# A change to a kernel

A Trainium2 kernel in raw Bass. Each change is traced through the code before it is run; then its result is given, and at the end why.

## The inputs

From the reference program:

~~~python
kernel_name = 'mk_early_fusion_d1_tok_img256_r4_36b31c'
~~~

The reference program's inputs, by name, type and shape:

~~~text
x: float32 [64, 64, 64, 64]
txt: float32 [64, 128, 64]
L0_tok_ln_q_w: float32 [64]
L0_tok_ln_q_b: float32 [64]
L0_tok_Wq: float32 [64, 64]
L0_tok_ln_kv_w: float32 [64]
L0_tok_ln_kv_b: float32 [64]
L0_tok_Wkv: float32 [128, 64]
L0_tok_proj_w: float32 [64, 64]
L0_tok_proj_b: float32 [64]
L0_attn_gamma: float32 [64]
L0_attn_beta: float32 [64]
L0_attn_Wq: float32 [64, 256]
L0_attn_Wk: float32 [64, 256]
L0_attn_Wv: float32 [64, 256]
L0_attn_Wg: float32 [64, 256]
L0_attn_bg: float32 [256]
L0_attn_Wo: float32 [256, 64]
L0_attn_bo: float32 [64]
L0_ffn_route_id: int32 [64]
L0_ffn_Wi: float32 [128, 64]
L0_ffn_bi: float32 [128]
L0_ffn_Wr: float32 [2, 16, 128, 128]
L0_ffn_br: float32 [2, 16, 128]
L0_ffn_Ws: float32 [2, 1, 128, 128]
L0_ffn_bs: float32 [2, 1, 128]
L0_ffn_Wo: float32 [64, 128]
L0_ffn_bo: float32 [64]
~~~

## The kernel

This version passes the check below. Parts that the changes do not touch are left out, as marked.

~~~python
from contextlib import ExitStack
import numpy as np
import concourse.bass as bass
from concourse import mybir
ALU = mybir.AluOpType
ACT = mybir.ActivationFunctionType
AX = mybir.AxisListType.X
F32 = mybir.dt.float32
F16 = mybir.dt.float16
I32 = mybir.dt.int32
NEWTON = 3
ROOT_STEPS = 3 * NEWTON + 1
P = 128
EPS = 1e-5
def wait(eng, semaphore, value):
    if isinstance(value, int) and value <= 0:
        return
    eng.wait_ge(semaphore, value)
def spread(ap, axis, count):
    ap = ap.unsqueeze(axis)
# ... lines 21 to 36 stand in the diff
    def sb(self, name, shape, dtype=F32):
        return self.stack.enter_context(self.nc.sbuf_tensor(self.prefix + name, shape, dtype))
    def ps(self, name, shape, dtype=F32):
        return self.stack.enter_context(self.nc.psum_tensor(self.prefix + name, shape, dtype))
    def sem(self, name):
        return self.stack.enter_context(self.nc.semaphore(self.prefix + name))
def setup_weights(nc, m, w, k):
    with ExitStack() as stack:
        t = Memory(nc, stack)
        C = 64
        wkv = t.sb("wkv", [P, C])
        wv = t.sb("wv", [C, C])
        wq2 = t.sb("wq2", [C, 2, C])
        proj2 = t.sb("proj2", [C, 2, C])
        kvw_row = t.sb("kvw_row", [P, C])
        kvb_row = t.sb("kvb_row", [C, C])
        wkv_sum = t.sb("wkv_sum", [P, 1])
        wkv2 = t.sb("wkv2", [P, 2, C])
        wvb = t.sb("wvb", [C, C])
        vbias = t.sb("vbias", [C, 1])
        ones = t.sb("ones", [C, P])
        vbias_cols = t.sb("vbias_cols", [C, P])
        projT = t.sb("projT", [C, C])
        projb_row = t.sb("projb_row", [P, C])
        qkvg = t.sb("qkvg", [P, 4, 256])
        qkvg_s = t.sb("qkvg_s", [P, 1024])
        wr = t.sb("wr", [P, 32, P])
        ws = t.sb("ws", [P, 2, P])
        brs = t.sb("brs", [32, P])
        bss = t.sb("bss", [32, P])
        wi = t.sb("wi", [P, 2, C])
        wi_s = t.sb("wi_s", [P, P])
        wo_nat = t.sb("wo_nat", [C, P])
        bank = [t.ps(f"sbank{i}", [P, 512]) for i in range(2)]
        loaded, zeroed, made = t.sem("loaded"), t.sem("zeroed"), t.sem("made")
        vec, product, moved = t.sem("vec"), t.sem("product"), t.sem("moved")
        n_loads = [0]
        with nc.Block() as block:
            @block.sync
            def _(sp):
                def load(dst, src):
                    sp.dma_start(dst, src).then_inc(loaded, 16)
                    n_loads[0] += 16
                load(wkv[:], w["tok_Wkv"])
                load(wv[:], w["tok_Wkv"][C:2 * C, :])
                for d in range(2):
                    load(wq2[:, d, :], w["tok_Wq"])
                    load(proj2[:, d, :], w["tok_proj_w"])
                    load(k.lnq_w[d * C:(d + 1) * C, :], w["tok_ln_q_w"].unsqueeze(1))
                    load(k.lnq_b[d * C:(d + 1) * C, :], w["tok_ln_q_b"].unsqueeze(1))
                    for n, name in enumerate(("attn_Wq", "attn_Wk", "attn_Wv", "attn_Wg")):
                        load(qkvg[d * C:(d + 1) * C, n, :], w[name])
                    load(wi[:, d, :], w["ffn_Wi"])
                load(kvw_row[:], w["tok_ln_kv_w"].partition_broadcast(P))
# ... lines 91 to 108 left out
            def _(pool):
# ... lines 110 to 120 left out
            def _(dve):
                def step(instruction):
                    steps[0] += 1
                    instruction.then_inc(vec, 1)
                    dve.wait_ge(vec, steps[0])
                dve.wait_ge(loaded, n_loads[0])
                dve.wait_ge(made, 2)
                for img in range(2):
                    step(dve.memset(k.centre[64 * img:64 * img + 64, 64 * img:64 * img + 64], -1.0 / C))
                step(dve.tensor_tensor(k.centre[:], k.centre[:], k.ident[:], ALU.add))
                step(dve.tensor_reduce(k.parity[:], k.ident[:].rearrange("p (t a) -> p a t", a=2), AX, ALU.add))
                step(dve.tensor_tensor(wkv[:], wkv[:], kvw_row[:], ALU.mult))
                step(dve.tensor_reduce(wkv_sum[:], wkv[:], AX, ALU.add))
                step(dve.tensor_scalar(wkv_sum[:], wkv_sum[:], -1.0 / C, None, ALU.mult))
                for d in range(2):
                    step(dve.tensor_scalar(wkv2[:, d, :], wkv[:], wkv_sum[:, 0:1], None, ALU.add))
                step(dve.tensor_tensor(wvb[:], wv[:], kvb_row[:], ALU.mult))
                step(dve.tensor_reduce(vbias[:], wvb[:], AX, ALU.add))
                step(dve.tensor_scalar(vbias_cols[:], ones[:], vbias[:, 0:1], None, ALU.mult))
                step(dve.tensor_scalar(qkvg_s[:], qkvg[:].rearrange("p a b -> p (a b)"), 64.0, None, ALU.mult))
# ... lines 141 to 145 left out
                for hi, lo, whole in split:
                    step(dve.tensor_copy(hi, whole))
                    step(dve.tensor_tensor(lo, whole, hi, ALU.subtract))
                for n in range(2):
                    step(dve.tensor_tensor(ws[:, n, :], ws[:, n, :], k.ident[:], ALU.add))
                    for e in range(16):
                        step(dve.tensor_tensor(wr[:, 16 * n + e, :], wr[:, 16 * n + e, :], ws[:, n, :], ALU.add))
                step(dve.tensor_tensor(brs[:], brs[:], bss[:], ALU.add))
                def copy(n, dst, src, scale=1.0):
                    dve.wait_ge(product, n + 1)
                    dve.tensor_scalar(dst, src, scale, None, ALU.mult).then_inc(moved, 1)
                def halves(n, dst, src_of, scale=1.0):
                    dve.wait_ge(product, n + 1)
                    dve.tensor_scalar(dst[0:64, 0:64], src_of(0), scale, None, ALU.mult)
                    dve.tensor_scalar(dst[64:128, 64:128], src_of(1), scale, None, ALU.mult).then_inc(moved, 1)
# ... lines 161 to 170 left out
                for half in range(2):
                    last = dve.tensor_tensor(k.tok_const[:, 64 * half:64 * half + 64], bank[0][:, 0:64],
                                             projb_row[:], ALU.add)
                last.then_inc(moved, 1)
                dve.wait_ge(product, 6)
                dve.tensor_scalar(wi_s[:], bank[1][:, 0:128], 64.0, None, ALU.mult).then_inc(moved, 1)
                dve.wait_ge(moved, 6)
                step(dve.tensor_copy(k.wi_hi[:], wi_s[:]))
                step(dve.tensor_tensor(k.wi_lo[:], wi_s[:], k.wi_hi[:], ALU.subtract))
# ... lines 180 to 184 left out
            def _(pe):
# ... lines 186 to 205 left out
def local_attention(nc, x, k):
    PAIRS, RING = 32, 4
    ROOTING = ROOT_STEPS + 1
    with ExitStack() as stack:
# ... lines 210 to 213 left out
        squares, var = t.sb("squares", [P, 34, 2]), t.sb("var", [P, 68])
        mean_sq = t.sb("mean_sq", [P, 4, 64])
        root, half_sq = t.sb("root", [P, 68]), t.sb("half_sq", [P, 68])
        rstd = [t.sb(f"rstd{i}", [P, 34, 2]) for i in range(2)]
# ... lines 218 to 236 left out
        feat_part, feat_done, x_turned, squared = t.sem("feat_part"), t.sem("feat_done"), t.sem("x_turned"), t.sem("squared")
        feat_turned, feat_ready, feat_squared = t.sem("feat_turned"), t.sem("feat_ready"), t.sem("feat_squared")
        rooting, rstd_ready = t.sem("rooting"), t.sem("rstd_ready")
# ... lines 240 to 247 left out
        def over_pairs(eng, first, body, tail):
# ... lines 249 to 251 left out
            with eng.Fori(1, PAIRS // RING - 1) as g:
                for slot in range(RING):
                    body(g * RING + slot, slot)
            for slot in range(RING):
                body(PAIRS - RING + slot, slot)
            tail()
        def known(r, least, most):
            return not isinstance(r, int) or least <= r <= most
        with nc.Block() as block:
            @block.sync
            def _(sp):
                def load(r, slot):
                    if known(r, RING, PAIRS):
# ... lines 265 to 276 left out
            def _(pool):
                def features(r, slot, half):
# ... lines 279 to 282 left out
                    pool.tensor_tensor(f1[:], xp[:, 0, :], xp[:, 1, :], ALU.add).then_inc(feat_part, 1)
                    for i in (2, 3):
                        pool.wait_ge(feat_part, 4 * u + i - 1)
                        pool.tensor_tensor(f1[:], f1[:], xp[:, i, :], ALU.add).then_inc(feat_part, 1)
                    pool.wait_ge(feat_part, 4 * u + 3)
                    f = f1[:].rearrange("p (t j) -> p t j", j=4)
                    pool.tensor_tensor(f2[:], f[:, :, 0:2], f[:, :, 2:4], ALU.add).then_inc(feat_part, 1)
                    pool.wait_ge(feat_part, 4 * u + 4)
                    wait(pool, feat_turned, r - 1)
                    pool.tensor_tensor(feat_ch[slot % 2][:, half, :], f2[:, :, 0], f2[:, :, 1], ALU.add).then_inc(feat_done, 1)
                def sum_pixels(u, par):
                    wait(pool, wv_done, 4 * u + 4)
                    w = wv[par]
                    for n, half in enumerate((8, 4, 2)):
                        pool.tensor_tensor(w[:, 0:half], w[:, 0:half], w[:, half:2 * half], ALU.add).then_inc(agg_part, 1)
                        pool.wait_ge(agg_part, 3 * u + n + 1)
                    wait(pool, agg_n_ready, u - 1)
                    pool.tensor_tensor(agg[par][:], w[:, 0], w[:, 1], ALU.add).then_inc(agg_ready, 1)
                def first():
                    for r in range(2):
                        for half in range(2):
                            features(r, r, half)
                def body(r, slot):
                    more = known(r, 0, PAIRS - 3)
                    if more:
                        features(r + 2, (slot + 2) % RING, 0)
                    if known(r, 1, PAIRS):
                        sum_pixels(2 * r - 1, 1)
                    if more:
                        features(r + 2, (slot + 2) % RING, 1)
                    sum_pixels(2 * r, 0)
                over_pairs(pool, first, body, lambda: sum_pixels(2 * PAIRS - 1, 1))
            @block.scalar
            def _(act):
                def copy(dst, src, after, count, done, scale=1.0):
                    act.wait_ge(after, count)
                    act.activation(dst, src, ACT.Copy, scale=scale).then_inc(done, 1)
                def square_pixels(r, half, i):
                    step = 8 * r + 4 * half + i
                    act.wait_ge(x_turned, step + 1)
                    if half == 0 and i == 0:
                        wait(act, rooting, ROOTING * (r - 1) + 1)
                    for j in range(4):
                        for img in range(2):
                            group = 16 * half + 4 * i + j
                            act.activation(x_bank[i % 2][:, j, img], x_bank[i % 2][:, j, img], ACT.Square,
                                           accum_out=squares[:, group, img:img + 1]).then_inc(squared, 1)
                def patch_means(r, slot):
                    wait(act, feat_c_ready, r - 1)
                    copy(feat[slot % 2][:], q_bank[:, 0:256], feat_turned, r + 1, feat_ready, 1.0 / 16)
                    wait(act, feat_squared, 4 * r)
                    for n in range(4):
                        act.activation(mean_sq[:, n], q_bank[:, 256 + 64 * n:320 + 64 * n], ACT.Square, scale=1.0 / 16,
                                       accum_out=squares[:, 32 + n // 2, n % 2:n % 2 + 1]).then_inc(feat_squared, 1)
                def affine_means(r):
                    act.wait_ge(q_turned, r + 1)
                    act.activation(q_hatT[:], q_bank[:, 0:256], ACT.Identity, bias=k.lnq_b[:, 0:1],
                                   scale=k.lnq_w[:, 0:1]).then_inc(q_hatT_ready, 1)
                def move_queries(r, slot):
                    wait(act, kq_done, 8 * (r - 2) + 8)
                    copy(q[slot % 2][:].rearrange("p a b -> p (a b)"), q_bank[:, 256:512], q_mm, r + 1, q_ready)
                def exponential(u, par):
                    act.wait_ge(shifted, u + 1)
                    act.activation(expo[par][:], logit[par][:], ACT.Exp).then_inc(exp_ready, 1)
                def turned(u):
                    copy(aggT[:], a_bank[:, 0:128], agg_turned, u + 1, aggT_ready)
                def first():
                    for half in range(2):
# ... lines 351 to 375 stand in the diff
                    turned(2 * PAIRS - 1)
                over_pairs(act, first, body, tail)
            @block.tensor
            def _(pe):
                def turn_pixels(r, slot, half, i):
                    step = 8 * r + 4 * half + i
                    if half == 0 and i == 0:
                        loaded(pe, r, slot)
                    wait(pe, squared, 8 * step - 8)
                    pixels = x_pair[slot][:, i, 512 * half:512 * half + 512].rearrange("p (t j) -> p j t", j=4)
                    for j in range(4):
                        last = pe.matmul(x_bank[i % 2][:, j].rearrange("p m c -> p (m c)"), pixels[:, j, :], k.centre[:],
                                         start=True, stop=True)
                    last.then_inc(x_turned, 1)
                def prepare_a(r, slot):
                    pe.wait_ge(feat_done, 2 * r + 2)
                    wait(pe, q_ready, r)
                    for half in range(2):
                        pe.transpose(q_bank[:, P * half:P * half + P], feat_ch[slot % 2][:, half, :], k.ident[:])
                    for half in range(2):
                        last = pe.matmul(q_bank[:, 256 + P * half:256 + P * half + P], feat_ch[slot % 2][:, half, :],
                                         k.centre[:], start=True, stop=True)
                    last.then_inc(feat_turned, 1)
                def prepare_b(r, slot):
                    pe.wait_ge(q_hat_ready, r + 1)
                    for half in range(2):
                        last = pe.transpose(q_bank[:, P * half:P * half + P],
                                            q_hat[:, P * half:P * half + P], k.ident[:])
                    last.then_inc(q_turned, 1)
                def queries(r, slot):
                    pe.wait_ge(q_hatT_ready, r + 1)
                    for half in range(2):
                        last = pe.matmul(q_bank[:, 256 + P * half:256 + P * half + P], q_hatT[:, P * half:P * half + P],
                                         k.w_q[:], start=True, stop=True)
                    last.then_inc(q_mm, 1)
                def project_pixels(u, slot, half, i, banks, weights, done, used):
                    wait(pe, used, 4 * u + i - 1)
                    pixels = x_pair[slot][:, i, 512 * half:512 * half + 512].rearrange("p (t j) -> p j t", j=4)
                    for j in range(4):
                        last = pe.matmul(banks[i % 2][:, j, :], pixels[:, j, :], weights[:], start=True, stop=True)
                    last.then_inc(done, 1)
                def keys(u, slot, half, i):
                    project_pixels(u, slot, half, i, k_bank, k.w_k, k_mm, kq_done)
                def values(u, slot, half, i):
                    project_pixels(u, slot, half, i, v_bank, k.w_v, v_mm, wv_done)
                def turn(u):
                    pe.wait_ge(agg_n_ready, u + 1)
                    wait(pe, h_ready, u)
                    pe.transpose(a_bank[:, 0:P], agg_n[:], k.ident[:]).then_inc(agg_turned, 1)
                def project(u):
                    pe.wait_ge(aggT_ready, u + 1)
                    pe.matmul(a_bank[:, P:2 * P], aggT[:], k.w_proj[:], start=True, stop=True).then_inc(proj_mm, 1)
                def first():
                    for half in range(2):
# ... lines 430 to 435 stand in the diff
                    for half in range(2):
# ... lines 437 to 448 stand in the diff
                        if before:
                            turn(u - 2)
                        if more and half == 0:
# ... lines 452 to 457 stand in the diff
                    for u in (2 * PAIRS - 2, 2 * PAIRS - 1):
                        turn(u)
                        project(u)
# ... lines 461 to 481 stand in the diff
                    dve.scalar_tensor_tensor(out=q_hat[:].rearrange(view, g=4), in0=q_bank[:, 256:512].rearrange(view, g=4),
                                             scalar=1.0 / 16, in1=spread(rstd[slot % 2][:, 32:34].rearrange("p g m -> p (g m)"), 2, 64),
                                             op0=ALU.mult, op1=ALU.mult).then_inc(q_hat_ready, 1)
                def residual(r, slot):
                    wait(dve, h_ready, 2 * (r - 2) + 2)
                    dve.wait_ge(feat_ready, r + 1)
                    dve.tensor_tensor(feat_c[slot % 2][:].rearrange("p (f m) -> p f m", f=2),
                                      feat[slot % 2][:].rearrange("p (f m) -> p f m", f=2),
                                      spread(k.tok_const[:], 1, 2), ALU.add).then_inc(feat_c_ready, 1)
                def score(u, r, slot, half, i):
                    dve.wait_ge(k_mm, 4 * u + i + 1)
                    dve.tensor_tensor(kq[:, 4 * i:4 * i + 4, :], k_bank[i % 2][:],
                                      spread(q[slot % 2][:, half, :], 1, 4), ALU.mult).then_inc(kq_done, 1)
                def sum_scores(u, half):
                    dve.wait_ge(kq_done, 4 * u + 4)
                    wait(dve, exp_ready, u - 1)
                    dve.tensor_reduce(logit[half][:], kq[:].rearrange("p n (h d) -> p (n h) d", d=8), AX, ALU.add).then_inc(logits_raw, 1)
                def shift(u, r, slot, par):
                    half = par
                    dve.wait_ge(logits_raw, u + 1)
                    dve.wait_ge(rstd_ready, r + 1)
                    rs = rstd[slot % 2][:, 16 * half:16 * half + 16].rearrange("p g m -> p (g m)")
                    dve.tensor_tensor(logit[par][:].rearrange("p (a h) -> p a h", h=8),
                                      logit[par][:].rearrange("p (a h) -> p a h", h=8),
                                      spread(rs, 2, 8), ALU.mult).then_inc(logits_ready, 1)
                    dve.wait_ge(logits_ready, u + 1)
                    dve.tensor_reduce(top[:], logit[par][:].rearrange("p (n g) -> p g n", g=16), AX, ALU.max).then_inc(top_ready, 1)
                    dve.wait_ge(top_ready, u + 1)
                    dve.tensor_tensor(logit[par][:].rearrange("p (n g) -> p n g", g=16),
                                      logit[par][:].rearrange("p (n g) -> p n g", g=16),
                                      spread(top[:], 1, 16), ALU.subtract).then_inc(shifted, 1)
                def weights(u, slot, half):
                    dve.wait_ge(exp_ready, u + 1)
                    wait(dve, wv_done, 4 * u)
                    rs = rstd[slot % 2][:, 16 * half:16 * half + 16].rearrange("p g m -> p (g m)")
                    dve.tensor_tensor(weight[:].rearrange("p (a h) -> p a h", h=8),
                                      expo[half][:].rearrange("p (a h) -> p a h", h=8),
                                      spread(rs, 2, 8), ALU.mult).then_inc(weight_ready, 1)
                    dve.tensor_reduce(denom[:], expo[half][:].rearrange("p (n g) -> p g n", g=16), AX, ALU.add).then_inc(denom_ready, 1)
                    dve.wait_ge(denom_ready, u + 1)
                    dve.reciprocal(inv[half][:], denom[:]).then_inc(inv_ready, 1)
                    dve.wait_ge(weight_ready, u + 1)
                    wait(dve, agg_ready, u - 1)
                def weigh(u, half, i):
                    dve.wait_ge(v_mm, 4 * u + i + 1)
                    dve.tensor_tensor(wv[half][:, 4 * i:4 * i + 4, :].rearrange("p n (h d) -> p (n h) d", d=8),
                                      v_bank[i % 2][:].rearrange("p n (h d) -> p (n h) d", d=8),
                                      spread(weight[:, 64 * i:64 * i + 64], 2, 8), ALU.mult).then_inc(wv_done, 1)
                def normalise(u, half):
                    dve.wait_ge(agg_ready, u + 1)
                    dve.wait_ge(inv_ready, u + 1)
                    wait(dve, agg_turned, u)
                    dve.tensor_tensor(agg_n[:].rearrange("p (g d) -> p g d", d=8),
                                      agg[half][:].rearrange("p (g d) -> p g d", d=8),
                                      spread(inv[half][:], 2, 8), ALU.mult).then_inc(agg_n_ready, 1)
                def finish(u, r, slot, half):
                    dve.wait_ge(proj_mm, u + 1)
                    dve.wait_ge(feat_c_ready, r + 1)
                    dve.tensor_tensor(k.h_tok[:, bass.ds(2 * r, 2), half, :],
                                      a_bank[:, P:2 * P].rearrange("p (m c) -> p m c", m=2),
# ... lines 542 to 547 stand in the diff
                    more, nxt, prev = known(r, 0, PAIRS - 2), (slot + 1) % RING, (slot - 1) % RING
                    before = known(r, 1, PAIRS)
                    for half in range(2):
                        u = 2 * r + half
                        if half or before:
                            weights(u - 1, slot if half else prev, 1 - half)
                        dve.wait_ge(q_ready, r + 1)
                        for i in range(4):
                            score(u, r, slot, half, i)
                            if half or before:
# ... lines 558 to 566 stand in the diff
                        if more and half:
                            residual(r + 1, nxt)
                def tail():
                    last = PAIRS - 1
                    weights(2 * last + 1, RING - 1, 1)
                    for i in range(4):
                        weigh(2 * last + 1, 1, i)
                    for half in range(2):
                        normalise(2 * last + half, half)
                        finish(2 * last + half, last, RING - 1, half)
                over_pairs(dve, first, body, tail)
def normalise_and_turn(nc, tokens, target_of, stores, var_scale, var_add, k, affine):
    ALL, GROUPS = 192, 24
    chunks, banks = ALL // GROUPS, GROUPS // 8
    with ExitStack() as stack:
        t = Memory(nc, stack, "attn_" if affine else "ffn_")
        stats = t.sb("stats", [P, ALL // 2, 2, 3])
        var, root, half_sq, rstd = (t.sb(n, [P, ALL]) for n in ("var", "root", "half_sq", "rstd"))
        normed = [t.sb(f"normed{i}", [P, GROUPS, 64]) for i in range(2)]
        split = [t.sb(f"split{i}", [P, GROUPS, 2, 64], F16) for i in range(2)]
        bank = [t.ps(f"turn{i}", [P, 8, P], F16) for i in range(2 * banks)]
        stored, measured, rooting, rstd_ready = t.sem("stored"), t.sem("measured"), t.sem("rooting"), t.sem("rstd_ready")
        centred, scaled, weighted, norm_ready = t.sem("centred"), t.sem("scaled"), t.sem("weighted"), t.sem("norm_ready")
        hi_ready, split_ready, turned, moved = t.sem("hi_ready"), t.sem("split_ready"), t.sem("turned"), t.sem("moved")
        def over_chunks(eng, body, tail=None):
            for c in range(2):
                body(c, c)
            with eng.Fori(1, chunks // 2) as g:
                for c in range(2):
                    body(2 * g + c, c)
            if tail:
                tail()
        def started(n):
            return not isinstance(n, int) or n >= 0
        with nc.Block() as block:
            @block.sync
            def _(sp):
                for dst, src in stores:
                    sp.dma_start(dst, src).then_inc(stored, 16)
                sp.wait_ge(stored, 16 * len(stores))
            @block.vector
            def _(dve):
                with dve.Fori(0, chunks) as c:
                    for i in range(GROUPS // 2):
                        dve.bn_stats(stats[:, bass.ds(c * (GROUPS // 2) + i, 1)].rearrange("p g m s -> p (g m s)"),
                                     tokens[:, bass.ds(c * GROUPS + 2 * i, 2), :].rearrange("p m c -> p c m")).then_inc(measured, 1)
                dve.wait_ge(measured, ALL // 2)
                count = [0]
                def step(instruction):
                    instruction.then_inc(rooting, 1)
                    count[0] += 1
# ... lines 618 to 625 stand in the diff
                    z = normed[par]
                    wait(dve, split_ready, n - 1)
                    dve.tensor_tensor(z[:], tokens[:, bass.ds(n * GROUPS, GROUPS), :],
                                      means[:, bass.ds(n * GROUPS, GROUPS), 1:2].to_broadcast([P, GROUPS, 64]),
                                      ALU.subtract).then_inc(centred, 1)
                    dve.wait_ge(centred, n + 1)
                    dve.tensor_tensor(z[:], z[:], rstd[:, bass.ds(n * GROUPS, GROUPS)].unsqueeze(2).to_broadcast([P, GROUPS, 64]),
                                      ALU.mult).then_inc(scaled if affine else norm_ready, 1)
                    if affine:
                        dve.wait_ge(scaled, n + 1)
                        dve.tensor_tensor(z[:], z[:], spread(k.gamma_row[:], 1, GROUPS), ALU.mult).then_inc(weighted, 1)
                def second_part(n, par):
                    dve.wait_ge(hi_ready, n + 1)
                    dve.tensor_tensor(split[par][:, :, 1, :], normed[par][:], split[par][:, :, 0, :],
                                      ALU.subtract).then_inc(split_ready, 1)
                def body(n, par):
                    normalise(n, par)
                    if started(n - 1):
                        second_part(n - 1, 1 - par)
                over_chunks(dve, body, lambda: second_part(chunks - 1, 1))
            if affine:
                @block.gpsimd
                def _(pool):
                    def body(n, par):
                        pool.wait_ge(weighted, n + 1)
                        pool.tensor_tensor(normed[par][:], normed[par][:], spread(k.beta_row[:], 1, GROUPS),
                                           ALU.add).then_inc(norm_ready, 1)
                    over_chunks(pool, body)
            @block.tensor
            def _(pe):
                def body(n, par):
                    pe.wait_ge(split_ready, n + 1)
                    for a in range(banks):
                        wait(pe, moved, banks * (n - 2) + a + 1)
                        for i in range(8):
                            last = pe.transpose(bank[par * banks + a][:, i, :],
                                                split[par][:, 8 * a + i].rearrange("p s c -> p (s c)"), k.ident16[:])
                        last.then_inc(turned, 1)
                over_chunks(pe, body)
            @block.scalar
            def _(act):
                def first_part(n, par):
                    act.wait_ge(norm_ready, n + 1)
                    wait(act, turned, banks * (n - 1))
                    act.activation(split[par][:, :, 0, :], normed[par][:], ACT.Copy).then_inc(hi_ready, 1)
                def move(n, par):
                    for a in range(banks):
                        act.wait_ge(turned, banks * n + a + 1)
                        act.activation(target_of(n, a), bank[par * banks + a][:], ACT.Copy).then_inc(moved, 1)
                def body(n, par):
                    first_part(n, par)
                    if started(n - 1):
                        move(n - 1, 1 - par)
                over_chunks(act, body, lambda: move(chunks - 1, 1))
def tied_scores(nc, zT, h_half, h_source, k):
    with ExitStack() as stack:
# ... lines 682 to 699 left out
        with nc.Block() as block:
            @block.sync
            def _(sp):
# ... lines 703 to 705 left out
            def _(pe):
# ... lines 707 to 736 left out
            def _(act):
# ... lines 738 to 743 left out
            def _(dve):
                for u in range(len(UNITS)):
                    for a in range(1, 16, 2):
                        move(dve, u, a, moved_v, lambda o, i: dve.tensor_scalar(o, i, 1.0 / 64, None, ALU.mult))
                dve.wait_ge(summed, len(UNITS))
                scale = 32 ** -0.5 * 384 ** -0.5
                for h in range(2):
                    last = dve.tensor_scalar(score[64 * h:64 * h + 64], s_bank[64 * h:64 * h + 64, :, h, :], scale, None, ALU.mult)
# ... lines 752 to 757 left out
                dve.tensor_reduce(denom[:], score[:], AX, ALU.add).then_inc(vec, 1)
# ... lines 759 to 761 left out
                for a in range(2):
                    last = dve.tensor_tensor(att2[:, :, :, a], score[:], spread(inv[:], 2, 64), ALU.mult)
                last.then_inc(vec, 1)
                for g in range(4):
                    dve.wait_ge(att_turned, g + 1)
                    for h in range(2):
                        last = dve.tensor_tensor(k.att_blocks[:, 2 * g + h].rearrange("p (s a) -> p s a", a=2),
                                                 spread(t_bank[g % 2][:, 64 * h:64 * h + 64], 2, 2),
                                                 spread(k.parity[:], 1, 64), ALU.mult)
                    last.then_inc(att_used, 1)
def tied_output(nc, zT, h_half, k):
    CH, CHUNKS, PEEL, LAG = 8, 24, 4, 3
    with ExitStack() as stack:
# ... lines 775 to 798 left out
        with nc.Block() as block:
            @block.gpsimd
            def _(pool):
                pool.tensor_tensor(h_half, h_half, spread(k.attn_bo_row[:], 1, 192), ALU.add).then_inc(biased, 1)
            @block.tensor
            def _(pe):
# ... lines 805 to 821 left out
                def turn(n, par, a):
# ... lines 823 to 838 left out
                def body(n, par):
                    for a in range(4):
# ... lines 841 to 846 left out
                        if inside(n - 2):
                            turn(n - 2, par, a)
# ... lines 849 to 852 left out
            def _(act):
# ... lines 854 to 875 left out
            def _(dve):
                def bias_gates(n, par, a):
                    dve.wait_ge(g_mm, 4 * n + a + 1)
                    wait(dve, gated_ready, 4 * (n - 2) + 4)
                    dve.scalar_tensor_tensor(out=gate[par][:, 2 * a:2 * a + 2], in0=g_bank[a % 2][:], scalar=1.0 / 64,
                                             in1=spread(k.bg_row[:], 1, 2), op0=ALU.mult, op1=ALU.add).then_inc(gate_raw, 1)
                def multiply(n, par, a):
# ... lines 883 to 886 left out
                    dve.tensor_tensor(gated[par][:, :, 64 * a:64 * a + 64].rearrange(view, h=2), o_bank[a % 2][:],
                                      gate[par][:, :, 64 * a:64 * a + 64].rearrange(view, h=2), ALU.mult).then_inc(gated_ready, 1)
                def add(n):
                    dve.wait_ge(out_mm, 4 * n + 4)
                    dve.wait_ge(biased, 1)
                    dve.tensor_tensor(h_half[:, bass.ds(n * CH, CH), :], h_half[:, bass.ds(n * CH, CH), :], r_bank[:],
                                      ALU.add).then_inc(added, 1)
                def body(n, par):
                    for a in range(4):
                        if inside(n):
                            bias_gates(n, par, a)
                        if a == 0 and inside(n - 3):
                            add(n - 3)
# ... lines 900 to 902 left out
def feed_forward(nc, zT, h_dram, out, k):
    B, L, RING = 64, 384, 4
    with ExitStack() as stack:
        t = Memory(nc, stack)
        w_sel = [t.sb(f"w_sel{i}", [P, 2, P + 1]) for i in range(RING)]
        hid = [[t.sb(f"hid{n}_{i}", [P, L]) for i in range(2)] for n in range(3)]
        res = [t.sb(f"res{i}", [P, 3, 64]) for i in range(RING)]
        final = [t.sb(f"final{i}", [P, 3, 64]) for i in range(RING)]
        bank = [[t.ps(f"ff_bank{n}_{i}", [P, 512]) for i in range(2)] for n in range(4)]
# ... lines 912 to 929 left out
        with nc.Block() as block:
            @block.gpsimd
            def _(pool):
# ... lines 933 to 939 left out
            def _(sp):
# ... lines 941 to 953 left out
            def _(pe):
                def layer(n, b, slot):
# ... lines 956 to 966 left out
                    elif n < 3:
# ... lines 968 to 982 left out
            def _(act):
# ... lines 984 to 996 left out
            def _(dve):
                def hidden(b, slot):
# ... lines 999 to 1001 left out
                    dve.tensor_scalar(hid[1][par][:], bank[1][par][:, 0:L], w_sel[slot][:, 0, P:P + 1], 0.0,
                                      ALU.add, ALU.max).then_inc(relu[1], 1)
                def finish(b, slot):
                    dve.wait_ge(res_ready[slot], count(16, b, slot))
                    dve.tensor_tensor(res[slot][:], res[slot][:], spread(k.ffn_bo_row[:], 1, 3), ALU.add).then_inc(res_biased, 1)
# ... lines 1007 to 1010 left out
                    dve.tensor_tensor(final[slot][:], bank[3][slot % 2][:, 0:192].rearrange("p (j c) -> p j c", j=3),
                                      res[slot][:], ALU.add).then_inc(final_ready, 1)
                def body(b, slot):
                    for n, step in ((3, finish), (1, hidden)):
                        if inside(b - n):
                            step(b - n, (slot - n) % RING)
# ... lines 1017 to 1032 left out
def early_fusion(nc, x, w, out):
# ... lines 1034 to 1037 left out
    with ExitStack() as outer:
# ... lines 1039 to 1050 left out
        normalise_and_turn(nc, tokens, lambda n, a: columns[:, bass.ds(n * 24 + 8 * a, 8), :],
                           stores, (1 + EPS) / C, EPS * EPS, k, True)
# ... lines 1053 to 1055 left out
        normalise_and_turn(nc, h_half, lambda n, a: z2[:, bass.ds(n * 24 + 8 * a, 8), :],
                           [(h2_dram.rearrange(halves, a=2), h_half)], 1.0 / C, EPS, k, False)
# ... lines 1058 to 1073 left out
~~~

## The check

Each version is built for the chip and then run in the instruction-level simulator with its race detector on. The run must end, and the outputs must be finite and agree with the reference within bounds. A version can fail by a data race, a semaphore race, a deadlock, NaN or inf, wrong values, a read of memory that it has not written, or a refusal by the build. The simulator fills memory that was never written with NaN and refuses most reads of bytes that still belong to an earlier tile.

## Change 1, to the kernel above

~~~diff
--- before.py
+++ after.py
@@ -21,16 +21,13 @@
     shape = list(ap.shape)
     shape[axis] = count
     return ap.to_broadcast(shape)
-def inverse_root(dve, step, out_step, var, root, half_sq, out):
+def guess_root(dve, step, var, root):
     step(dve.tensor_scalar(root.bitcast(I32), var.bitcast(I32), 1, None, ALU.logical_shift_right))
     step(dve.tensor_scalar(root.bitcast(I32), root.bitcast(I32), -1.0, float(0x5F3759DF), ALU.mult, ALU.add))
-    for turn in range(NEWTON):
-        step(dve.scalar_tensor_tensor(out=half_sq, in0=root, scalar=-0.5, in1=root, op0=ALU.mult, op1=ALU.mult))
-        step(dve.tensor_tensor(half_sq, half_sq, var, ALU.mult))
-        if turn == NEWTON - 1:
-            out_step(lambda: dve.scalar_tensor_tensor(out=out, in0=half_sq, scalar=1.5, in1=root, op0=ALU.add, op1=ALU.mult))
-        else:
-            step(dve.scalar_tensor_tensor(out=root, in0=half_sq, scalar=1.5, in1=root, op0=ALU.add, op1=ALU.mult))
+def newton_root(dve, step, var, root, half_sq, out):
+    step(dve.scalar_tensor_tensor(out=half_sq, in0=root, scalar=-0.5, in1=root, op0=ALU.mult, op1=ALU.mult))
+    step(dve.tensor_tensor(half_sq, half_sq, var, ALU.mult))
+    return dve.scalar_tensor_tensor(out=out, in0=half_sq, scalar=1.5, in1=root, op0=ALU.add, op1=ALU.mult)
 class Memory:
     def __init__(self, nc, stack, prefix=""):
         self.nc, self.stack, self.prefix = nc, stack, prefix
@@ -351,25 +348,29 @@
                         for i in range(4):
                             square_pixels(0, half, i)
                     patch_means(0, 0)
+                    for i in range(4):
+                        square_pixels(1, 0, i)
+                    affine_means(0)
+                    move_queries(0, 0)
                 def body(r, slot):
                     more = known(r, 0, PAIRS - 2)
                     before = known(r, 1, PAIRS)
                     for half in range(2):
                         u = 2 * r + half
                         for i in range(4):
-                            if half == 0 and i == 2:
-                                affine_means(r)
-                                if before:
-                                    exponential(u - 1, 1)
-                                move_queries(r, slot)
-                            if half and i == 1:
-                                exponential(u - 1, 0)
-                            if more:
-                                square_pixels(r + 1, half, i)
+                            if i == 0 and (half or before):
+                                exponential(u - 1, 1 - half)
+                            if half and known(r, 0, PAIRS - 3):
+                                square_pixels(r + 2, 0, i)
+                            if half == 0 and more:
+                                square_pixels(r + 1, 1, i)
                         if before:
                             turned(u - 2)
                         if more and half == 0:
                             patch_means(r + 1, (slot + 1) % RING)
+                        if more and half:
+                            affine_means(r + 1)
+                            move_queries(r + 1, (slot + 1) % RING)
                 def tail():
                     exponential(2 * PAIRS - 1, 1)
                     turned(2 * PAIRS - 2)
@@ -430,6 +431,10 @@
                         for i in range(4):
                             turn_pixels(0, 0, half, i)
                     prepare_a(0, 0)
+                    for i in range(4):
+                        turn_pixels(1, 1, 0, i)
+                    prepare_b(0, 0)
+                    queries(0, 0)
                 def body(r, slot):
                     more, nxt, prev = known(r, 0, PAIRS - 2), (slot + 1) % RING, (slot - 1) % RING
                     before = known(r, 1, PAIRS)
@@ -437,12 +442,10 @@
                         u = 2 * r + half
                         place = (u - 1, slot, 0) if half else (u - 1, prev, 1)
                         for i in range(4):
-                            if half == 0 and i == 2:
-                                prepare_b(r, slot)
-                            if more:
-                                turn_pixels(r + 1, nxt, half, i)
-                            if half == 0 and i == 2:
-                                queries(r, slot)
+                            if half and known(r, 0, PAIRS - 3):
+                                turn_pixels(r + 2, (slot + 2) % RING, 0, i)
+                            if half == 0 and more:
+                                turn_pixels(r + 1, nxt, 1, i)
                             keys(u, slot, half, i)
                             if half or before:
                                 values(*place, i)
@@ -452,6 +455,9 @@
                             prepare_a(r + 1, nxt)
                         if before:
                             project(u - 2)
+                        if more and half:
+                            prepare_b(r + 1, nxt)
+                            queries(r + 1, nxt)
                 def tail():
                     for i in range(4):
                         values(2 * PAIRS - 1, RING - 1, 1, i)
@@ -461,21 +467,25 @@
                 over_pairs(pe, first, body, tail)
             @block.vector
             def _(dve):
-                def normalise_means(r, slot):
-                    dve.wait_ge(feat_squared, 4 * r + 4)
-                    dve.wait_ge(squared, 64 * r + 64)
-                    n = [ROOTING * r]
+                def root_part(r, slot, i):
+                    n = [ROOTING * r + (0, 3, 6, 9)[i]]
                     def step(instruction):
                         instruction.then_inc(rooting, 1)
                         n[0] = n[0] + 1
                         dve.wait_ge(rooting, n[0])
-                    step(dve.tensor_scalar(var[:], squares[:].rearrange("p g m -> p (g m)"), 1.0 / 64, EPS,
-                                           ALU.mult, ALU.add))
-                    def last(instruction):
+                    if i == 0:
+                        dve.wait_ge(feat_squared, 4 * r + 4)
+                        dve.wait_ge(squared, 64 * r + 64)
+                        step(dve.tensor_scalar(var[:], squares[:].rearrange("p g m -> p (g m)"), 1.0 / 64, EPS,
+                                               ALU.mult, ALU.add))
+                        guess_root(dve, step, var[:], root[:])
+                    elif i < NEWTON:
+                        step(newton_root(dve, step, var[:], root[:], half_sq[:], root[:]))
+                    else:
                         wait(dve, wv_done, 8 * (r - 1))
-                        instruction().then_inc(rstd_ready, 1)
-                    inverse_root(dve, step, last, var[:], root[:], half_sq[:],
-                                 rstd[slot % 2][:].rearrange("p g m -> p (g m)"))
+                        newton_root(dve, step, var[:], root[:], half_sq[:],
+                                    rstd[slot % 2][:].rearrange("p g m -> p (g m)")).then_inc(rstd_ready, 1)
+                def normalise_means(r, slot):
                     view = "p (g c) -> p g c"
                     dve.wait_ge(rstd_ready, r + 1)
                     wait(dve, q_turned, r)
@@ -542,6 +552,8 @@
                                       feat_c[slot % 2][:, P * half:P * half + P].rearrange("p (m c) -> p m c", m=2),
                                       ALU.add).then_inc(h_ready, 1)
                 def first():
+                    for i in range(4):
+                        root_part(0, 0, i)
                     normalise_means(0, 0)
                     residual(0, 0)
                 def body(r, slot):
@@ -558,9 +570,11 @@
                                 weigh(u - 1, 1 - half, i)
                             if before and i == 2:
                                 normalise(u - 2, half)
-                        sum_scores(u, half)
+                            if more and half:
+                                root_part(r + 1, nxt, i)
                         if more and half:
                             normalise_means(r + 1, nxt)
+                        sum_scores(u, half)
                         shift(u, r, slot, half)
                         if before:
                             finish(u - 2, r - 1, prev, half)
@@ -618,8 +632,10 @@
                     dve.wait_ge(rooting, count[0])
                 step(dve.tensor_scalar(var[:], stats[:, :, :, 2].rearrange("p g m -> p (g m)"), var_scale, var_add,
                                        ALU.mult, ALU.add))
-                inverse_root(dve, step, lambda instruction: instruction().then_inc(rstd_ready, 1),
-                             var[:], root[:], half_sq[:], rstd[:])
+                guess_root(dve, step, var[:], root[:])
+                for _ in range(NEWTON - 1):
+                    step(newton_root(dve, step, var[:], root[:], half_sq[:], root[:]))
+                newton_root(dve, step, var[:], root[:], half_sq[:], rstd[:]).then_inc(rstd_ready, 1)
                 dve.wait_ge(rstd_ready, 1)
                 means = stats[:].rearrange("p g m s -> p (g m) s")
                 def normalise(n, par):
~~~

### Trace

1. Hunks in order.
   - Helpers: `inverse_root` becomes `guess_root` plus `newton_root`, touching `var`, `root`, `half_sq` and `out`.
   - Scalar `first`/`body`: `square_pixels` runs half a pair earlier, and `affine_means`/`move_queries` go to the end of the previous pair. `exponential` goes to i == 0. Touches `x_bank`, `squares`, `q_bank`, `q_hatT`, `q`.
   - Tensor `first`/`body`: the same shift for `turn_pixels`, `prepare_b` and `queries`.
   - Vector: `normalise_means` is split, and `root_part(r, slot, i)` takes the root steps. `first` runs all four parts.
   - Vector `body`: `root_part` runs inside the i loop, and `sum_scores` follows `normalise_means`.
   - `normalise_and_turn`: the same root through the new helpers.

2. Do the `rooting` counts agree with ROOTING? ROOT_STEPS = 3*3+1 = 10, so ROOTING = 11. Part 0 has `var` and two guess steps: 0 to 3. Part 1 has two inner steps and the outer `step(newton_root(...))`: 3 to 6. Part 2: 6 to 9. Part 3 has two inner steps: 9 to 11, and its final instruction increments `rstd_ready`. The start values `(0, 3, 6, 9)[i]` match. Python evaluates `newton_root` before the outer `step`, so the two inner instructions are emitted and waited for first. In-place `root` is elementwise, as before.

3. Helper use in `normalise_and_turn`: 1 + 2 + 2*3 + 2 = 11 counted steps, then `rstd_ready` reaches 1 and `dve.wait_ge(rstd_ready, 1)` follows. The arithmetic is three Newton turns as before. No printed line still calls `inverse_root`.

4. `squares` is a single buffer. Can Scalar overwrite it before Vector has read it? `square_pixels(r + 2, 0, 0)` waits for `rooting` at 11*(r+1)+1, which is part 0's first step for pair r+1, the only reader of `squares`. For r = 0 that is 12; pair 1's count starts at 11, so 12 is exactly the `var` instruction. In `first`, `square_pixels(1, 0, 0)` waits for 1, pair 0's `var`. The half-1 squares come later on Scalar's FIFO queue, behind that wait.

5. `patch_means(r+1)` writes groups 32 and 33 in body r, half 0. Its guard used to be the `rooting` wait in the same body. Now `square_pixels(r+1, 0, 0)` sat in body r-1, half 1 (or in `first`) and waited for 11*r+1, so pair r's `var` has read those groups. The earlier wait on Scalar's own queue closes this.

6. Does part 0 for pair r+1 see all squares? It waits for `squared` at 64*(r+1)+64 and `feat_squared` at 4*(r+1)+4. Scalar emits squares in the order (0,0),(0,1),(1,0) in `first`, (1,1) then (2,0) in body 0: steps 0..7, 8..11, 12..15, 16..19. Pair 1's count of 128 means steps 0..15. Steps 16 onward cannot increment earlier because of the wait in step 4, and the order is monotone anyway.

7. `x_bank`: `turn_pixels` waits for `squared` at 8*step-8, so step-2, the last user of bank i % 2, is complete. Tensor's order of steps is the same as Scalar's. At step 16 the wait is 120, which covers squares of steps 0..14; bank 0's last user was step 14. Scalar waits for `x_turned` at step+1 before touching the bank. Both directions are ordered.

8. Start-up cycle? Tensor `first`: turns 0..7, `prepare_a(0)`, turns 8..11. Turn 10 waits for `squared` 72, from Scalar's step 8, which waits for `rooting` 1. Vector's part 0 waits for `squared` 64 and `feat_squared` 4, both from Scalar before step 8, the latter fed by `prepare_a(0)`, issued before turn 8. Vector then finishes the root, `q_hat_ready` = 1 frees `prepare_b(0)`, `q_turned` frees `affine_means(0)`, then `queries(0)` and `move_queries(0, 0)`. No cycle.

9. Middle trip, r = 4. Half 0: Scalar's `exponential(7, 1)` needs `shifted` 8, from Vector's shift(7) at the end of body 3. Scalar then squares (5,1), fed by Tensor's turns of (5,1), runs `turned(6)` and `patch_means(5)`. The latter needs `feat_turned` 6 from `prepare_a(5)`, which needs `q_ready` 5 from `move_queries(4)` in body 3. Vector's shift(8) needs, among others, keys, `q_ready` 5 and `rstd_ready` 5, all earlier.

10. Half 1, r = 4: `exponential(8, 0)` needs `shifted` 9, given. Vector does score(9, i=0) and weigh(8, i=0), then part 0 for pair 5, whose counts come from half 0. Tensor's turn (6,0,2) waits for Scalar's square (6,0,0), which waits for `rooting` 56. Before blocking there Tensor has issued keys and values 0 and 1, so Vector can reach part 0. Part 3 waits for `wv_done` 8*4 = 32, units 0..7, already weighed in half 0. This closes.

11. End of half 1: Vector emits `normalise_means(5)` before finish(7). Tensor does turn(7), project(7), then `prepare_b(5)`; Scalar does turned(7), then `affine_means(5)`. Vector's `normalise_means(5)` waits for `rstd_ready` 6 and `q_turned` 5, both earlier. finish(7) waits for `proj_mm` 8, which does not depend on `prepare_b(5)`. No cycle.

12. Is `rstd` overwritten too soon? Part 3 of pair r+1 writes `rstd[(r+1) % 2]`, last used by pair r-1 up to weights(2r-1). `wv_done` >= 8r covers weigh(2r-1), which follows `weight_ready`. In half 1 the live reader weights(2r) uses the other buffer. shift(2r+1) also reads `rstd[r % 2]`.

13. `q`: `move_queries(r+1)` waits for `kq_done` 8*(r-1)+8 = 8r, all scores of pairs up to r-1, so `q[(r+1) % 2]` is free; pair r's scores use the other buffer. `q_hatT`: `q_turned` r+2 comes from a Tensor transpose issued after queries(r); the Trainium skill states that matmuls complete in program order. Moreover move_queries(r) waited for `q_mm` r+1.

14. `q_bank` across engines: `prepare_a(r+1)` follows `q_ready` r+1; Scalar's mean reads end at `feat_squared` 4r+8; Vector reads after that, through part 0's wait earlier on its queue. Tensor writes after `q_hat_ready`, Scalar after `q_turned`, Tensor after `q_hatT_ready`, Scalar after `q_mm`. The Trainium skill warns that any two engines on one bank and quadrant collide; here each hand-over has a semaphore.

15. `sum_scores` moved: it still follows all scores of u (`kq_done` 4u+4) and precedes shift, which waits for `logits_raw` u+1, before the next unit's scores overwrite `kq`. No wait depends on its older place.

16. Slots and ends. `(slot + 2) % RING` matches pair r+2, as Pool's features use it. The left-out lines hold the loader's waits; Pool already consumes pair r+2 in body r. Last trips: r = 29 turns and squares (31,0); r = 30 does (31,1), the root and queries of 31; r = 31 adds nothing. `exponential` covers 61 and 62 in r = 31, and 63 in the tail. In the loop r is at most 27, so the conditions that `known` lets through are valid.

17. Weighing: counts, buffers and ends all close. The riskiest new access is Scalar's early write of `squares` for pair r+2 while Vector roots pair r+1, closed by `wait(act, rooting, ROOTING * (r - 1) + 1)`. What remains is the unseen loader and builder limits. The forecast is a pass.

Verdict before the run: it passes the check (chance of passing: 90 in 100).

### Result

The version passed the check.

## Why change 1 passed

A near version deadlocked:

~~~text
DeadlockException: Deadlock detected!
simulate(): machine quiescent with 60 timeline(s) still parked — deadlock:
  core 0 I-12611: parked on SemWait { wait: SyncWait { sync_type: semaphore, id: 114, ant_name: Some("feat_turned"), wait_mode: sem_ge_reg, wait_value: None, wait_reg: Some("SP_tmp_433") }, receive_overhead_ns: 0 }
  core 0 I-1443: parked on SemWait { wait: SyncWait { sync_type: semaphore, id: 117, ant_name: Some("rooting"), wait_mode: sem_ge_imm, wait_value: Some(12), wait_reg: None }, receive_overhead_ns: 8 }
[cut]
~~~

From that version to this one:

~~~diff
--- before.py
+++ after.py
@@ -359,5 +359,5 @@
                         u = 2 * r + half
                         for i in range(4):
-                            if i == 1 and (half or before):
+                            if i == 0 and (half or before):
                                 exponential(u - 1, 1 - half)
                             if half and known(r, 0, PAIRS - 3):
~~~

The risk is a cycle between Scalar and Vector in the second half of a pair. For r = 0, `square_pixels(2, 0, 0)` waits for `rooting` at 11*1+1 = 12, the first step of `root_part(1, nxt, 0)`. Vector issues that step only after `weights(0, 0, 0)`, which begins with `dve.wait_ge(exp_ready, u + 1)` and so needs `exponential(0, 0)`.

Here `if i == 0 and (half or before):` puts `exponential(0, 0)` ahead of the `rooting` wait on Scalar's in-order queue. It needs only `shifted` 1, from the shift that ends half 0, so Vector gets through `weights` and reaches the root.

The near version used `i == 1`. Scalar then met the `rooting` wait at i = 0 with the exponential queued behind it, while Vector waited for `exp_ready` 1. The message shows I-1443 parked on `rooting` with value 12, exactly that wait. The `feat_turned` waiter is likely a consequence; its register name `SP_tmp_433` suggests the sync engine, whose loader lines are left out. The rule is from the code: a result needed before another engine can raise a semaphore must, if it comes from the same in-order queue as the wait on that semaphore, be issued before that wait. The Trainium skill's PSUM page states the strict FIFO for ScalarE and VectorE.

The trace in hindsight. The forecast was right. Step 10 decided it: it places `exponential(8, 0)` before the wait for `rooting` 56 and has Vector reach part 0. It leaves out that `weights(8, ...)` waits for `exp_ready` 9 before any of unit 9's scores, so the exponential's position is never shown to be what breaks the cycle. Step 17 ranks the early write of `squares` first and treats its wait only as protection, not as one side of a possible deadlock. The result settles step 17's doubt about the left-out loader and build limits, for the simulator only; no run on a chip is shown.

To carry over. When a wait is moved earlier on one in-order queue, list what the engine that raises it must first receive from that same queue, and check that each such instruction is issued ahead of the wait.
